# A change to a kernel

A Trainium2 kernel in Tile. Each change is traced through the code before it is run; then its result is given, and at the end why.

## The inputs

From the reference program:

~~~python
kernel_name = 'mk_adj_resnorm_d4_adj_128_b6d986'
~~~

The reference program's inputs, by name, type and shape:

~~~text
x: float32 [16, 1024, 128]
adj: float32 [16, 1024, 1024]
nodemask: bool [16, 1024]
L0_gnn_Wv: float32 [128, 128]
L0_gnn_bv: float32 [128]
L0_gnn_Wk: float32 [128, 128]
L0_gnn_bk: float32 [128]
L0_gnn_Wq: float32 [128, 128]
L0_gnn_bq: float32 [128]
L1_gnn_W: float32 [256, 128]
L1_gnn_b: float32 [128]
L2_gnn_W1: float32 [128, 256]
L2_gnn_b1: float32 [256]
L2_gnn_W2: float32 [256, 128]
L2_gnn_b2: float32 [128]
L2_gnn_eps: float32 [1]
L3_gnn_Wr1: float32 [128, 128]
L3_gnn_Wx1: float32 [128, 128]
L3_gnn_b1: float32 [128]
L3_gnn_g1: float32 [128]
L3_gnn_be1: float32 [128]
L3_gnn_Wr2: float32 [128, 128]
L3_gnn_Wx2: float32 [128, 128]
L3_gnn_b2: float32 [128]
L3_gnn_g2: float32 [128]
L3_gnn_be2: float32 [128]
L3_gnn_Wr3: float32 [128, 128]
L3_gnn_Wx3: float32 [128, 128]
L3_gnn_b3: float32 [128]
L3_gnn_g3: float32 [128]
L3_gnn_be3: float32 [128]
L3_gnn_Wl: float32 [384, 128]
L3_gnn_bl: float32 [128]
~~~

## The kernel

This version passes the check below.

~~~python
from contextlib import ExitStack
import numpy as np
import concourse.bass as bass
from concourse import mybir
from concourse._compat import with_exitstack
from concourse.masks import make_identity
F32 = mybir.dt.float32
F32R = mybir.dt.float32r
BF = mybir.dt.bfloat16
F8 = mybir.dt.float8e4
U8 = mybir.dt.uint8
AF = mybir.ActivationFunctionType
ALU = mybir.AluOpType
PSUM = bass.MemoryType.PSUM
DRAM = bass.MemoryType.DRAM
B, N, D, H2 = 16, 1024, 128, 256
P = 128
T = N // P
GS = 7
CH = 126
GC = CH // GS
NG = -(-N // GS)
TG = 21
R, G = 32, 4
K, Q = N // R, B // G
FAR = 2.0**16
LOWEST = -(2.0**100)
MAGIC = 2.0**23
CLAMP_HI = 90000000000000.0
PENALTY = 2.0**100
LN_EPS = 1e-5
def subset_tables():
    s = np.arange(P)
    lit = np.zeros((CH, GC, P), np.float32)
    for j in range(CH):
        lit[j, j // GS] = np.where((s >> (j % GS)) & 1, 1.0, -1.0)
    size = sum((s >> k) & 1 for k in range(GS))
    return lit, (1.0 - size).astype(np.float32).reshape(P, 1)
@with_exitstack
def tile_graph_layers(ctx: ExitStack, tc, a, out):
    nc = tc.nc
    x, adj, adjT = a["x"], a["adj"], a["adjT"]
    halves = (slice(0, 512), slice(512, 1024))
    consts = ctx.enter_context(tc.tile_pool(name="consts", bufs=1))
    dram = ctx.enter_context(tc.tile_pool(name="dram", bufs=1, space=DRAM))
    small = ctx.enter_context(tc.tile_pool(name="small", bufs=3))
    psum = ctx.enter_context(tc.tile_pool(name="psum", bufs=2, space=PSUM))
    def wide(name, tag="wide", bufs=2):
        return psum.tile([P, N], F32, tag=tag, name=name, bufs=bufs)
    def bank(name, dtype=F32):
        return psum.tile([P, 2048 // (2 if dtype == BF else 4)], dtype, tag="bank", name=name, bufs=2)
    ident = consts.tile([P, P], F32, name="ident")
    make_identity(nc, ident)
    ident_b = consts.tile([P, P], BF, name="ident_b")
    make_identity(nc, ident_b)
    penalty = consts.tile([P, P], BF, name="penalty")
    nc.vector.tensor_scalar_mul(penalty, ident, PENALTY)
    ones = consts.tile([P, P], F32, name="ones")
    nc.vector.memset(ones, 1.0)
    ones_b = consts.tile([P, P], BF, name="ones_b")
    nc.vector.memset(ones_b, 1.0)
    mhalf = consts.tile([P, T], F32, name="mhalf")
    nc.vector.memset(mhalf, -0.5)
    lit = consts.tile([CH, GC, P], F8, name="lit")
    nc.gpsimd.dma_start(out=lit, in_=a["lit"])
    one_less = consts.tile([P, 1], F32, name="one_less")
    nc.sync.dma_start(out=one_less, in_=a["one_less"])
    def weight(name, shape=(P, P), how=None, pool=consts):
        t = pool.tile(list(shape), F32, name="w_" + name)
        src = a[name] if how is None else a[name].rearrange(how[0], **how[1])
        nc.scalar.dma_start(out=t, in_=src)
        return t
    def column(name, n=1, pool=consts):
        return weight(name, (P, n), ("(c p) -> p c", {"p": P}), pool)
    def row(name, pool=consts):
        return weight(name, (1, P), ("(o f) -> o f", {"o": 1}), pool)
    WqT, WkT, WvT = (weight(f"L0_gnn_W{c}T") for c in "qkv")
    bq, bk, bv = column("L0_gnn_bq"), column("L0_gnn_bk"), row("L0_gnn_bv")
    W01 = weight("L1_gnn_W", (P, 2, P), ("(c p) o -> p c o", {"p": P}))
    b01 = column("L1_gnn_b")
    Wd = consts.tile([P, P], F32, name="Wd")
    nc.vector.tensor_sub(Wd, W01[:, 0, :], W01[:, 1, :])
    W1, b1 = weight("L2_gnn_W1", (P, H2)), column("L2_gnn_b1", 2)
    W2 = weight("L2_gnn_W2", (P, 2, P), ("(c p) o -> p c o", {"p": P}))
    b2 = row("L2_gnn_b2")
    eps1 = consts.tile([P, 1], F32, name="eps1")
    nc.scalar.dma_start(out=eps1, in_=a["L2_gnn_eps"].partition_broadcast(P))
    nc.vector.tensor_scalar_add(eps1, eps1, 1.0)
    half_mask = consts.tile([B, N], F32, name="half_mask")
    nc.gpsimd.dma_start(out=half_mask, in_=a["nodemask"])
    nm = consts.tile([P, T, B], F32, name="nm")
    pm = bank("pm")
    for t in range(T):
        nc.tensor.transpose(pm[:, t * B:(t + 1) * B], half_mask[:, t * P:(t + 1) * P], ident[:B, :B])
    nc.vector.tensor_copy(nm.rearrange("p t b -> p (t b)"), pm[:, :T * B])
    nc.vector.tensor_scalar(half_mask, half_mask, 0.5, None, op0=ALU.mult)
    half_rows = consts.tile([P, K, Q], F32, name="half_rows")
    for b in range(B):
        q, g = divmod(b, G)
        nc.gpsimd.dma_start(out=half_rows[g * R:(g + 1) * R, :, q],
                            in_=a["nodemask"][b].rearrange("(k r) -> r k", r=R))
    nc.vector.tensor_scalar(half_rows, half_rows, 0.5, None, op0=ALU.mult)
    of_graph = consts.tile([P, G], F32, name="of_graph")
    nc.vector.tensor_reduce(of_graph, ident.rearrange("p (g r) -> p g r", g=G), axis=mybir.AxisListType.X, op=ALU.add)
    above = consts.tile([P, Q, R], BF, name="above")
    nc.vector.memset(above, 1.0)
    running = consts.tile([P, Q, R], BF, name="running")
    nc.vector.memset(running, 1.0)
    nc.vector.memset(running[:, :, 0:1], 0.0)
    for g in range(G):
        nc.gpsimd.affine_select(out=above[g * R:(g + 1) * R], in_=above[g * R:(g + 1) * R], pattern=[[0, Q], [1, R]],
                                compare_op=ALU.is_gt, fill=0.0, base=0, channel_multiplier=-1)
    of_row = consts.tile([P, R], F32, name="of_row")
    nc.vector.tensor_reduce(of_row, ident.rearrange("p (g r) -> p r g", g=G), axis=mybir.AxisListType.X, op=ALU.add)
    X = {}
    x3 = [dram.tile([P, T, D], F32, name=f"x3_{b}") for b in range(B)]
    removed = dram.tile([K, P, Q, N], BF, name="removed")
    removed_T = dram.tile([K, P, Q, N], BF, name="removed_T")
    def transposed(dst, src):
        for h in range(2):
            p = bank("ptr")
            for t in range(4):
                nc.tensor.transpose(p[:, t * P:(t + 1) * P], src[:, 4 * h + t, :], ident)
            nc.scalar.copy(dst[:, halves[h]], p)
    def product(lhsT, rhs, name):
        p = wide(name)
        for s in halves:
            nc.tensor.matmul(p[:, s], lhsT, rhs[:, s], start=True, stop=True)
        return p
    def layernorm(dst, src):
        st = small.tile([P, T, 6], F32, name="ln_st")
        for t in range(T):
            nc.vector.bn_stats(out=st[:, t, :], in_=src[:, t, :])
        mv = small.tile([P, 4, T], F32, name="ln_mv")
        mean, apart, var, rs = (mv[:, i, :] for i in range(4))
        gp = nc.gpsimd
        gp.tensor_add(mean, st[:, :, 1], st[:, :, 4])
        gp.tensor_sub(apart, st[:, :, 1], st[:, :, 4])
        gp.tensor_scalar(mean, mean, -0.5, 0.0, op0=ALU.mult, op1=ALU.add)
        gp.tensor_mul(apart, apart, apart)
        gp.tensor_add(var, st[:, :, 2], st[:, :, 5])
        gp.tensor_scalar(var, var, 1.0 / D, LN_EPS, op0=ALU.mult, op1=ALU.add)
        gp.tensor_scalar(apart, apart, 0.25, 0.0, op0=ALU.mult, op1=ALU.add)
        gp.tensor_add(var, var, apart)
        gp.tensor_tensor(rs, var, mhalf, op=ALU.pow)
        gp.tensor_mul(mean, mean, rs)
        for t in range(T):
            gp.tensor_scalar(dst[:, t, :], src[:, t, :], rs[:, t:t + 1], mean[:, t:t + 1],
                             op0=ALU.mult, op1=ALU.add)
    def split(pool, src, left):
        parts = [pool.tile([P, T, D], BF, name=f"part{k}") for k in range(3)]
        for k in range(3):
            nc.scalar.copy(parts[k], left if k else src)
            if k < 2:
                nc.vector.tensor_sub(left, left if k else src, parts[k])
        return parts
    def aggregate(parts, m, name):
        p = wide(name)
        for s in halves:
            for c in range(T):
                for k in range(3):
                    nc.tensor.matmul(p[:, s], parts[k][:, c, :], m[:, c, s],
                                     start=(c == 0 and k == 0), stop=(c == T - 1 and k == 2))
        return p
    def layers_012():
        apool = es.enter_context(tc.tile_pool(name="apool", bufs=1))
        w4 = es.enter_context(tc.tile_pool(name="w4", bufs=1))
        dil = es.enter_context(tc.tile_pool(name="dil", bufs=1))
        w2 = es.enter_context(tc.tile_pool(name="w2", bufs=1))
        def attention(b, An):
            xT = w4.tile([P, N], F32, name="xT")
            transposed(xT, X[b])
            qT = w4.tile([P, N], F32, name="qT")
            kT = w4.tile([P, N], F32, name="kT")
            for w, bias, dst in ((WqT, bq, qT), (WkT, bk, kT)):
                nc.scalar.activation(dst, product(w, xT, "pqk"), AF.Relu, bias=bias)
            nc.gpsimd.tensor_scalar(kT, kT, -1.0, 0.0, op0=ALU.mult, op1=ALU.add)
            v = w4.tile([P, T, D], F32, name="v")
            pv = wide("pv").rearrange("p (t d) -> p t d", d=D)
            for t in range(T):
                nc.tensor.matmul(pv[:, t, :], xT[:, t * P:(t + 1) * P], WvT, start=True, stop=False)
                nc.tensor.matmul(pv[:, t, :], ones[0:1, :], bv, start=False, stop=True)
            nc.scalar.activation(v, pv, AF.Relu)
            yield
            y = w4.tile([P, T, D], F32, name="y")
            for t in range(T):
                off = w4.tile([P, N], BF, name="off", tag="pen")
                nc.scalar.activation(off, An[:, t, :], AF.Identity, bias=ones[:, 0:1], scale=-1.0)
                psc = wide("psc")
                for s in halves:
                    nc.tensor.matmul(psc[:, s], qT[:, t * P:(t + 1) * P], kT[:, s], start=True, stop=False)
                    nc.tensor.matmul(psc[:, s], penalty, off[:, s], start=False, stop=True)
                e = w4.tile([P, N], F32, name="e", bufs=2)
                top = small.tile([P, 1], F32, name="top")
                nc.vector.tensor_scalar(e, psc, -CLAMP_HI, None, op0=ALU.max, op1=ALU.min, accum_out=top)
                total = small.tile([P, 1], F32, name="total")
                nc.scalar.activation(e, e, AF.Exp, bias=top, scale=-1.0, accum_out=total)
                eT = w4.tile([P, T, P], F32, name="eT")
                for h in range(2):
                    p = bank("pe")
                    for c in range(4):
                        nc.tensor.transpose(p[:, c * P:(c + 1) * P],
                                            e[:, (4 * h + c) * P:(4 * h + c + 1) * P], ident)
                    nc.scalar.copy(eT[:, 4 * h:4 * h + 4, :].rearrange("p c i -> p (c i)"), p)
                pav = bank("pav")
                for c in range(T):
                    nc.tensor.matmul(pav[:, :D], eT[:, c, :], v[:, c, :], start=(c == 0), stop=(c == T - 1))
                share = small.tile([P, 1], F32, name="share")
                nc.vector.reciprocal(share, total)
                nc.vector.scalar_tensor_tensor(y[:, t, :], pav[:, :D], share, X[b][:, t, :],
                                               op0=ALU.mult, op1=ALU.add)
                yield
            layernorm(X[b], y)
        def project(b):
            xT = w4.tile([P, N], F32, name="xT1")
            transposed(xT, X[b])
            q = w4.tile([P, NG * GS], F32, name="q", bufs=2)
            nc.scalar.copy(q[:, :N], product(W01[:, 1, :], xT, "pq"))
            nc.vector.memset(q[:, N:], LOWEST)
            p = w4.tile([P, N], F32, name="p", bufs=2)
            nc.scalar.activation(p, product(Wd, xT, "pp"), AF.Identity, bias=b01)
            return q, p
        last = done = None
        def look_up(g, best, parts, hot):
            pg = wide("pg")
            for s in halves:
                for k, part in enumerate(parts):
                    nc.tensor.matmul(pg[:, s], part, hot[:, s], start=(k == 0), stop=(k == 1))
            if g == 0:
                return nc.vector.tensor_copy(best, pg).ins
            return nc.vector.tensor_max(best, best, pg).ins
        def max_conv(b, q, p, AT, between):
            nonlocal last, done
            qg = q.rearrange("o (g s) -> o g s", s=GS)
            best = w4.tile([P, N], F32, name="best", bufs=2)
            for g0 in range(0, NG, TG):
                sub = w2.tile([P, TG, P], F32, name="sub")
                nc.vector.memset(sub[:, :, 0:1], LOWEST)
                for k in range(GS):
                    n = 1 << k
                    nc.vector.tensor_max(sub[:, :, n:2 * n], sub[:, :, 0:n],
                                         qg[:, g0:g0 + TG, k:k + 1].to_broadcast([P, TG, n]))
                for g in range(g0, g0 + TG):
                    at = (g - g0) % 3
                    if at == 0:
                        pt = bank("pt")
                        for k in range(3):
                            nc.tensor.transpose(pt[:, k * P:(k + 1) * P], sub[:, g - g0 + k, :], ident)
                        high = w2.tile([P, 3 * P], F32R, name="high", bufs=2)
                        nc.scalar.copy(high, pt[:, :3 * P])
                        low = w2.tile([P, 3 * P], F32R, name="low", bufs=2)
                        nc.vector.tensor_sub(low, pt[:, :3 * P], high.bitcast(F32))
                    c, r = divmod(g, GC)
                    hot = w2.tile([P, N], F32R, name="hot", bufs=2)
                    for s in halves:
                        pm = psum.tile([P, 512], F32, tag="subset", name="pm", bufs=2)
                        nc.tensor.matmul(pm, lit[:, r, :], AT[c][:, s], start=True, stop=True)
                        nc.scalar.activation(hot[:, s], pm, AF.Relu, bias=one_less)
                    if last is not None:
                        done = look_up(*last)
                    last = g, best, [t[:, at * P:(at + 1) * P] for t in (high, low)], hot
                    between(g, done)
            return best
        def finish(b, best, p):
            nonlocal last
            if last is not None and last[1] is best:
                look_up(*last)
                last = None
            nc.vector.tensor_add(best, best, p)
            nc.scalar.activation(best, best, AF.Relu)
            y = w4.tile([P, T, D], F32, name="y1", tag="xT1")
            for h in range(2):
                pt = bank("ph")
                for t in range(4):
                    nc.tensor.transpose(pt[:, t * P:(t + 1) * P],
                                        best[:, (4 * h + t) * P:(4 * h + t + 1) * P], ident)
                nc.vector.tensor_add(y[:, 4 * h:4 * h + 4, :], X[b][:, 4 * h:4 * h + 4, :],
                                     pt.rearrange("p (t d) -> p t d", d=D))
            layernorm(X[b], y)
        def gin(b, An):
            xT = w4.tile([P, N], F32, name="xT")
            transposed(xT, X[b])
            parts = split(w2, X[b], w4.tile([P, T, D], F32, name="left", tag="e", bufs=2))
            yield
            pa = aggregate(parts, An, "pa")
            hT = w4.tile([P, N], F32, name="hT", tag="pen")
            nc.vector.scalar_tensor_tensor(hT, xT, eps1, pa, op0=ALU.mult, op1=ALU.add)
            yield
            zT = []
            for k, name in ((0, "qT"), (1, "kT")):
                z = w4.tile([P, N], F32, name=name)
                nc.scalar.activation(z, product(W1[:, k * P:(k + 1) * P], hT, "pz"), AF.Relu, bias=b1[:, k:k + 1])
                zT.append(z)
                yield
            py = wide("py").rearrange("p (t d) -> p t d", d=D)
            y = w4.tile([P, T, D], F32, name="y")
            for t in range(T):
                nc.tensor.matmul(py[:, t, :], ones[0:1, :], b2, start=True, stop=False)
                for k in range(2):
                    nc.tensor.matmul(py[:, t, :], zT[k][:, t * P:(t + 1) * P], W2[:, k, :],
                                     start=False, stop=(k == 1))
                nc.vector.scalar_tensor_tensor(y[:, t, :], py[:, t, :], nm[:, t, b:b + 1], X[b][:, t, :],
                                               op0=ALU.mult, op1=ALU.add)
            yield
            layernorm(X[b], y)
            nc.sync.dma_start(out=x3[b], in_=X[b])
        def dilation():
            adj_q = adj.rearrange("(q g) n m -> g n q m", g=G)
            axis = mybir.AxisListType.X
            hit = dil.tile([B, R, R], BF, name="hit")
            nc.gpsimd.memset(hit, 0.0)
            def load(k):
                own = slice(k * R, (k + 1) * R)
                E = dil.tile([P, Q, N], U8, name="E", bufs=2)
                for g in range(G):
                    nc.gpsimd.dma_start(out=E[g * R:(g + 1) * R], in_=adj_q[g, own])
                gone_T = None
                if k > 1:
                    gone_T = dil.tile([P, Q, N], BF, name="gone_T")
                    for q in range(Q):
                        nc.sync.dma_start(out=gone_T[:, q, :(k - 1) * R],
                                          in_=removed_T[k, :, q, :(k - 1) * R])
                counts = dil.tile([P, 5, Q], F32, name="counts", bufs=2)
                nc.gpsimd.memset(counts, 0.0)
                V = dil.tile([B, R, R], BF, name="V", bufs=2)
                return E, V, gone_T, counts
            def prepare(k, E, V, gone_T, counts):
                own = slice(k * R, (k + 1) * R)
                square = dil.tile([P, Q, R], BF, name="square")
                nc.vector.tensor_copy(square, E[:, :, own])
                square_T = dil.tile([P, Q, R], BF, name="square_T")
                nc.vector.transpose(square_T.rearrange("p q m -> p (q m)"), square.rearrange("p q m -> p (q m)"))
                upper = dil.tile([P, Q, R], BF, name="upper")
                nc.vector.tensor_mul(upper, square, above)
                nc.vector.tensor_reduce(counts[:, 3, :], square, axis=axis, op=ALU.add)
                yield
                U = dil.tile([P, Q, R], BF, name="U")
                nc.vector.tensor_tensor_scan(U.rearrange("p q m -> p (q m)"), running.rearrange("p q m -> p (q m)"),
                                             upper.rearrange("p q m -> p (q m)"), 0.0, op0=ALU.mult, op1=ALU.add)
                nc.vector.tensor_copy(counts[:, 4, :], U[:, :, R - 1])
                nc.vector.tensor_sub(counts[:, 3, :], counts[:, 3, :], counts[:, 4, :])
                nc.vector.tensor_mul(upper, upper, square_T)
                far = dil.tile([P, Q, R], F32, name="far")
                nc.vector.scalar_tensor_tensor(far, U, FAR, upper, op0=ALU.add, op1=ALU.mult)
                Vp = dil.tile([P, Q, R], BF, name="Vp")
                nc.vector.tensor_scalar(Vp, far, -1.0, FAR, op0=ALU.mult, op1=ALU.add)
                Vd = dram.tile([B, R, R], BF, name=f"above{k}")
                for g in range(G):
                    nc.sync.dma_start(out=Vd.rearrange("(q g) n m -> g n q m", g=G)[g], in_=Vp[g * R:(g + 1) * R])
                nc.sync.dma_start(out=V, in_=Vd)
                yield
                for q in range(Q):
                    if k > 1:
                        nc.vector.scalar_tensor_tensor(
                            E[:, q, :(k - 1) * R], E[:, q, :(k - 1) * R], 1.0, gone_T[:, q, :(k - 1) * R],
                            op0=ALU.mult, op1=ALU.is_gt, accum_out=counts[:, 0, q:q + 1])
                    if k < K - 1:
                        junk = dil.tile([P, N], U8, name="junk")
                        nc.scalar.activation(junk[:, :N - (k + 1) * R], E[:, q, (k + 1) * R:], AF.Copy,
                                             accum_out=counts[:, 1, q:q + 1])
                    yield
            now, last_T = load(0), None
            for _ in prepare(0, *now):
                pass
            for k in range(K):
                E, V, _, counts = now
                own = slice(k * R, (k + 1) * R)
                if k:
                    prev = slice((k - 1) * R, k * R)
                    nc.vector.tensor_tensor(E[:, :, prev], E[:, :, prev], last_T[:, :, 0, :], op=ALU.is_gt)
                    nc.vector.tensor_reduce(counts[:, 2, :], E[:, :, prev], axis=axis, op=ALU.add)
                spread = dil.tile([P, 5, Q, G], F32, name="spread")
                nc.vector.tensor_mul(spread, counts.unsqueeze(3).to_broadcast([P, 5, Q, G]),
                                     of_graph.unsqueeze(1).unsqueeze(1).to_broadcast([P, 5, Q, G]))
                p = bank("pc")
                for c, slots in enumerate(((0, 2, 3), (1, 4))):
                    for i in slots:
                        nc.tensor.matmul(p[:B, c * R:(c + 1) * R], spread[:, i].rearrange("p q g -> p (q g)"), of_row,
                                         start=(i == slots[0]), stop=(i == slots[-1]))
                yield 1
                low = dil.tile([B, R], F32, name="low_counts")
                nc.vector.tensor_copy(low, p[:B, 0:R])
                rest = dil.tile([B, R], F32, name="rest")
                nc.vector.scalar_tensor_tensor(rest, p[:B, R:2 * R], 0.5, half_mask[:, own], op0=ALU.add, op1=ALU.mult)
                if k + 1 < K:
                    following = load(k + 1)
                    ahead = prepare(k + 1, *following)
                yield 1
                gp = nc.gpsimd
                for n in range(R - 1):
                    if n % 4 == 3 and k + 1 < K:
                        next(ahead, None)
                    m = slice(k * R + n, k * R + n + 1)
                    mine = low[:, n:n + 1]
                    sc = small.tile([B, 6], F32, name="sc")
                    half, sf, none, at, to = (sc[:, i:i + 1] for i in range(5))
                    gp.tensor_scalar(half, mine, half_mask[:, m], rest[:, n:n + 1], op0=ALU.mult, op1=ALU.add)
                    gp.tensor_scalar(sf, half, MAGIC, -MAGIC, op0=ALU.add, op1=ALU.add)
                    gp.tensor_scalar(sf, half, 5.5, sf, op0=ALU.is_gt, op1=ALU.mult)
                    gp.tensor_scalar(none, half, 1.0, FAR, op0=ALU.is_le, op1=ALU.mult)
                    gp.tensor_sub(at, mine, sf)
                    gp.tensor_scalar(to, at, sf, none, op0=ALU.subtract, op1=ALU.subtract)
                    last = small.tile([B, R], F32, name="last_rank")
                    gp.tensor_scalar(hit[:, n, n + 1:], V[:, n, n + 1:], at, None, op0=ALU.is_equal)
                    gp.tensor_scalar(last[:, n + 1:], V[:, n, n + 1:], to, None, op0=ALU.is_le)
                    gp.tensor_add(hit[:, n, n + 1:], hit[:, n, n + 1:], last[:, n + 1:])
                    gp.tensor_sub(low[:, n + 1:], low[:, n + 1:], hit[:, n, n + 1:])
                    yield 1.6
                hit_d = dram.tile([B, R, R], BF, name=f"hit{k}")
                nc.sync.dma_start(out=hit_d, in_=hit)
                hit_p = dil.tile([P, Q, R], BF, name="hit_p")
                for g in range(G):
                    nc.sync.dma_start(out=hit_p[g * R:(g + 1) * R],
                                      in_=hit_d.rearrange("(q g) n m -> g n q m", g=G)[g])
                yield B * NG / K - 61.1
                hit_T = dil.tile([P, Q, R], BF, name="hit_T")
                nc.vector.transpose(hit_T.rearrange("p q m -> p (q m)"), hit_p.rearrange("p q m -> p (q m)"))
                nc.vector.tensor_tensor(E[:, :, own], E[:, :, own], hit_T, op=ALU.is_gt)
                nc.vector.tensor_reduce(counts[:, 3, :], E[:, :, own], axis=axis, op=ALU.add)
                num = dil.tile([P, Q], F32, name="num")
                nc.vector.tensor_reduce(num, counts[:, 0:4, :].rearrange("p s q -> p q s"), axis=axis, op=ALU.add)
                yield 1
                half = dil.tile([P, Q], F32, name="half")
                nc.vector.scalar_tensor_tensor(half, num, 0.5, half_rows[:, k, :], op0=ALU.add, op1=ALU.mult)
                sf = dil.tile([P, Q], F32, name="sf")
                nc.vector.tensor_scalar(sf, half, MAGIC, -MAGIC, op0=ALU.add, op1=ALU.add)
                scale = dil.tile([P, Q], F32, name="scale")
                nc.vector.tensor_scalar(scale, half, 5.5, None, op0=ALU.is_gt)
                nc.vector.tensor_mul(sf, sf, scale)
                centre = dil.tile([P, Q], F32, name="centre")
                nc.vector.tensor_scalar_mul(centre, sf, -1.5)
                width = dil.tile([P, Q], F32, name="width")
                nc.vector.tensor_scalar(width, half, 1.0, -1.0, op0=ALU.is_gt, op1=ALU.add)
                nc.vector.scalar_tensor_tensor(width, sf, 0.5, width, op0=ALU.mult, op1=ALU.add)
                after = K - 1 - k
                if after:
                    last_T = dil.tile([P, Q, after, R], BF, name="last_T")
                yield 1
                ranks = [None] * Q
                for q in range(Q + 1):
                    if q < Q:
                        rank = ranks[q] = dil.tile([P, N], F32, name="rank", bufs=2)
                        nc.vector.tensor_tensor_scan(rank, E[:, q, :], E[:, q, :], 0.0, op0=ALU.add, op1=ALU.max)
                        nc.scalar.activation(rank, rank, AF.Abs, bias=centre[:, q:q + 1], scale=scale[:, q:q + 1])
                    if q:
                        gone = dil.tile([P, N], BF, name="gone", bufs=2)
                        nc.vector.scalar_tensor_tensor(gone, ranks[q - 1], width[:, q - 1:q], E[:, q - 1, :],
                                                       op0=ALU.is_equal, op1=ALU.mult)
                        nc.sync.dma_start(out=removed[k, :, q - 1, :], in_=gone)
                        if after:
                            nc.vector.transpose(last_T[:, q - 1].rearrange("p k r -> p (k r)"),
                                                gone[:, (k + 1) * R:])
                            if after > 1:
                                nc.sync.dma_start(out=removed_T[k + 2:, :, q - 1, own].rearrange("k p r -> p k r"),
                                                  in_=last_T[:, q - 1, 1:, :])
                    yield 1.5
                if after:
                    now = following
        def load_x(b):
            X[b] = apool.tile([P, T, D], F32, name="X", bufs=3)
            nc.sync.dma_start(out=X[b], in_=x[b].rearrange("(t p) d -> p t d", p=P))
        def load_rows(b):
            An = apool.tile([P, T, N], F8, name="An", bufs=2)
            nc.gpsimd.dma_start(out=An, in_=adj[b].rearrange("(t p) m -> p t m", p=P))
            return An
        def load_columns(b):
            AT = []
            for c in range(T + 1):
                rows = min(CH, N - c * CH)
                t = apool.tile([CH, N], F8, name="AT", bufs=2 * T + 2)
                if rows < CH:
                    nc.gpsimd.memset(t, 0.0)
                nc.gpsimd.dma_start(out=t[:rows], in_=adjT[b, c * CH:c * CH + rows])
                AT.append(t)
            return AT
        dilate = dilation()
        due = 0.0
        def behind(ins, start):
            for i in nc.cur_bb.bb.instructions[start:]:
                tc.add_manual_dep(i, ins.name, mybir.DependencyInfo(
                    mybir.DependencyClass.NoSync, mybir.DependencyReason.SCHED_ONLY), reason="pace")
        def others(b):
            if b:
                finish(b - 1, *ended[b - 1])
                yield 3
                for _ in gin(b - 1, An.pop(b - 1)):
                    yield 3
            if b + 1 < B:
                load_x(b + 1)
                An[b + 1] = load_rows(b + 1)
                AT[b + 1] = load_columns(b + 1)
                yield 6
                for _ in attention(b + 1, An[b + 1]):
                    yield 9
                qp[b + 1] = project(b + 1)
            yield NG
        load_x(0)
        An, AT, qp, ended = {0: load_rows(0)}, {0: load_columns(0)}, {}, {}
        for _ in attention(0, An[0]):
            pass
        qp[0] = project(0)
        for b in range(B):
            rest, turn = others(b), 0
            def between(g, ins):
                nonlocal due, turn
                while due <= b * NG + g:
                    start = len(nc.cur_bb.bb.instructions)
                    due += next(dilate, B * NG)
                    if ins is not None:
                        behind(ins, start)
                while turn <= g:
                    turn += next(rest)
            q, p = qp.pop(b)
            ended[b] = max_conv(b, q, p, AT.pop(b), between), p
            for _ in rest:
                pass
        finish(B - 1, *ended[B - 1])
        for rest in (gin(B - 1, An[B - 1]), dilate):
            for _ in rest:
                pass
    with ExitStack() as es:
        layers_012()
    xpool = ctx.enter_context(tc.tile_pool(name="xpool", bufs=1))
    sb = ctx.enter_context(tc.tile_pool(name="sb", bufs=1))
    kept = [dram.tile([P, T, N], F8, name=f"kept{b}") for b in range(B)]
    around = [dram.tile([P, N], F32, name=f"around{b}") for b in range(B)]
    hidden = [[dram.tile([P, N], F32, name=f"hidden{l}_{b}") for b in range(B)] for l in range(2)]
    degree = [dram.tile([N], F32, name=f"degree{b}") for b in range(B)]
    share = [dram.tile([N], F32, name=f"share{b}") for b in range(B)]
    there = [dram.tile([N], BF, name=f"there{b}") for b in range(B)]
    Wr, Wx, bs, gs, bes = ([f(f"L3_gnn_{w}{l}", pool=xpool) for l in (1, 2, 3)] for w, f in (
        ("Wr", weight), ("Wx", weight), ("b", column), ("g", column), ("be", column)))
    Wl = weight("L3_gnn_Wl", (P, 3, P), ("(c p) o -> p c o", {"p": P}), xpool)
    bl = column("L3_gnn_bl", pool=xpool)
    R3 = [xpool.tile([P, N], F32, name=f"r{b}") for b in range(B)]
    def rows_bank(name):
        return psum.tile([P, 4, D], F32, tag="subset", name=name, bufs=2)
    def load_edges(b):
        gone = sb.tile([P, T, N], F8, name="gone_all")
        q, g = divmod(b, G)
        rows = removed[:, g * R:(g + 1) * R, q, :].rearrange("(c k) r i -> k r c i", c=T)
        for k in range(P // R):
            nc.gpsimd.dma_start(out=gone[k * R:(k + 1) * R], in_=rows[k])
        near = sb.tile([P, T, N], F8, name="near", bufs=2)
        nc.gpsimd.dma_start(out=near, in_=adjT[b].rearrange("(c p) i -> p c i", p=P))
        return gone, near
    def edges(b):
        gone, near = load_edges(b)
        for c in range(T):
            for h, s in enumerate(halves):
                p = bank("pgone")
                nc.tensor.matmul(p, ident_b, gone[:, c, s], start=True, stop=False)
                for t in range(4):
                    nc.tensor.matmul(p[:, t * P:(t + 1) * P], gone[:, 4 * h + t, c * P:(c + 1) * P], ident_b,
                                     start=False, stop=(t == 3))
                nc.vector.tensor_tensor(near[:, c, s], near[:, c, s], p, op=ALU.is_gt, saturate=False)
        nc.sync.dma_start(out=kept[b], in_=near)
        deg = sb.tile([1, N], F32, name="deg", tag="sq", bufs=2)
        for s in halves:
            p = bank("pdeg")
            for c in range(T):
                nc.tensor.matmul(p, ones_b, near[:, c, s], start=(c == 0), stop=(c == T - 1))
            nc.scalar.copy(deg[:, s], p[0:1, :])
        nc.sync.dma_start(out=degree[b], in_=deg)
        d = sb.tile([T, P], F32, name="deg_t")
        nc.sync.dma_start(out=d, in_=degree[b].rearrange("(t i) -> t i", t=T))
        z = sb.tile([T, P], BF, name="there_t")
        nc.vector.tensor_scalar_min(z, d, 1.0)
        nc.sync.dma_start(out=there[b].rearrange("(t i) -> t i", t=T), in_=z)
        nc.vector.tensor_scalar_max(d, d, 1.0)
        nc.vector.reciprocal(d, d)
        nc.sync.dma_start(out=share[b].rearrange("(t i) -> t i", t=T), in_=d)
        return near
    def load_share(b):
        part = sb.tile([P, N], F32, name="share")
        nc.sync.dma_start(out=part, in_=share[b].partition_broadcast(P))
        return part
    def expanded(near):
        m = []
        for c in range(T):
            m.append(sb.tile([P, N], F32R, name="m", bufs=10))
            nc.scalar.copy(m[c], near[:, c, :])
        return m
    def convolve(src, m, part):
        high = sb.tile([P, T, D], F32R, name="high3")
        nc.scalar.copy(high, src)
        low = sb.tile([P, T, D], F32R, name="low3")
        nc.vector.tensor_sub(low, src, high.bitcast(F32))
        pa = wide("pagg")
        for c in range(T):
            for k, piece in enumerate((high, low)):
                for s in halves:
                    nc.tensor.matmul(pa[:, s], piece[:, c, :], m[c][:, s],
                                     start=(c == 0 and k == 0), stop=(c == T - 1 and k == 1))
        u = sb.tile([P, N], F32, name="u")
        nc.vector.tensor_mul(u, pa, part)
        return u
    def sage(b, u, h, z, weights):
        wr, wx, bias, extra = weights
        po = wide("po")
        for s in halves:
            nc.tensor.matmul(po[:, s], wx, h[:, s], start=True, stop=False)
            if extra is not None:
                nc.tensor.matmul(po[:, s], extra, z[:, s], start=False, stop=False)
            nc.tensor.matmul(po[:, s], wr, u[:, s], start=False, stop=True)
        o = sb.tile([P, N], F32, name="o", tag="sq", bufs=2)
        nc.scalar.activation(o, po, AF.Identity, bias=bias)
        r = sb.tile([P, T, D], F32, name="r_rows", bufs=2)
        n = small.tile([P, T], F32, name="length")
        rows = []
        for h in range(2):
            p = rows_bank("rows")
            for t in range(4):
                nc.tensor.transpose(p[:, t, :], o[:, (4 * h + t) * P:(4 * h + t + 1) * P], ident)
            sq = sb.tile([P, 4, D], F32, name="sq_rows", bufs=2)
            nc.scalar.activation(sq, p, AF.Square)
            nc.vector.tensor_reduce(n[:, 4 * h:4 * h + 4], sq, axis=mybir.AxisListType.X, op=ALU.add)
            rows.append(p)
        nc.vector.tensor_scalar_max(n, n, 1e-24)
        nc.gpsimd.tensor_tensor(n, n, mhalf, op=ALU.pow)
        nc.gpsimd.tensor_mul(n, n, nm[:, :, b])
        for h in range(2):
            q = slice(4 * h, 4 * h + 4)
            nc.vector.scalar_tensor_tensor(r[:, q, :], rows[h], 0.0, n[:, q].unsqueeze(2).to_broadcast([P, 4, D]),
                                           op0=ALU.max, op1=ALU.mult)
        return r
    def columns(b, r, stats):
        for h in range(2):
            p = bank("phid")
            for t in range(4):
                nc.tensor.transpose(p[:, t * P:(t + 1) * P], r[:, 4 * h + t, :], ident)
            nc.scalar.copy(R3[b][:, halves[h]], p)
            nc.vector.bn_stats(out=stats[:, 2 * b + h, :], in_=p)
    def in_rows(p):
        left = sb.tile([3, P], F32, name="left3")
        nc.vector.tensor_copy(left, p[:3, :P])
        e = sb.tile([3, P], BF, name="extra", bufs=2)
        nc.vector.memset(e, 0.0)
        for i in range(3):
            part = sb.tile([3, P], BF, name="part3")
            nc.vector.tensor_copy(part, left)
            if i < 2:
                nc.vector.tensor_sub(left, left, part)
            nc.vector.scalar_tensor_tensor(e, part, ident[:3, i:i + 1], e, op0=ALU.mult, op1=ALU.add)
        return e
    scaled = [None] * 3
    pl = xpool.tile([P, 1], F32, name="out_bias")
    nc.vector.tensor_copy(pl, bl)
    def batchnorm(l, stats):
        mv = sb.tile([P, 2], F32, name="mv")
        nc.vector.bn_aggr(out=mv, in_=stats.rearrange("p c s -> p (c s)"))
        st = sb.tile([P, 2], F32, name="st")
        scale, shift = st[:, 0:1], st[:, 1:2]
        nc.gpsimd.tensor_scalar(scale, mv[:, 1:2], 1e-5, None, op0=ALU.add)
        nc.gpsimd.tensor_tensor(scale, scale, mhalf[:, 0:1], op=ALU.pow)
        nc.vector.tensor_mul(scale, scale, gs[l])
        nc.vector.tensor_mul(shift, mv[:, 0:1], scale)
        nc.vector.tensor_sub(shift, bes[l], shift)
        scaled[l] = xpool.tile([P, P], F32, name=f"Wl_s{l}")
        wr = wx = bias = extra = None
        if l < 2:
            wr = sb.tile([P, P], F32, name="Wr_s", bufs=2)
            nc.vector.tensor_scalar_mul(wr, Wr[l + 1], scale)
            wx = sb.tile([P, P], F32, name="Wx_s", bufs=2)
            nc.vector.tensor_scalar_mul(wx, Wx[l + 1], scale)
            p = bank("pshift")
            nc.tensor.matmul(p[:, 0:1], Wx[l + 1], shift, start=True, stop=True)
            bias = sb.tile([P, 1], F32, name="bias_s", bufs=2)
            nc.vector.tensor_add(bias, bs[l + 1], p[:, 0:1])
            shifts = sb.tile([P, P], F32, name="shifts")
            nc.vector.tensor_scalar_mul(shifts, ones, shift)
            p = bank("pshift")
            nc.tensor.matmul(p[:, :P], shifts, Wr[l + 1], start=True, stop=True)
            extra = in_rows(p)
        nc.vector.tensor_scalar_mul(scaled[l], Wl[:, l, :], scale)
        p = bank("pshift")
        nc.tensor.matmul(p[:, 0:1], Wl[:, l, :], shift, start=True, stop=True)
        nc.vector.tensor_add(pl, pl, p[:, 0:1])
        return wr, wx, bias, extra
    def pass_on(b, l, r, m, part, stats):
        columns(b, r, stats)
        nc.sync.dma_start(out=hidden[l][b], in_=R3[b])
        nc.sync.dma_start(out=around[b], in_=convolve(r, m, part))
    stats = sb.tile([P, 2 * B, 6], F32, name="stats", bufs=2)
    weights = Wr[0], Wx[0], bs[0], None
    near = {b: edges(b) for b in range(2)}
    for b in range(B):
        x0 = sb.tile([P, T, D], F32, name="h", bufs=2)
        nc.sync.dma_start(out=x0, in_=x3[b])
        part = load_share(b)
        m = expanded(near.pop(b))
        transposed(R3[b], x0)
        r = sage(b, convolve(x0, m, part), R3[b], None, weights)
        pass_on(b, 0, r, m, part, stats)
        if b + 2 < B:
            near[b + 2] = edges(b + 2)
    def second(b):
        u = sb.tile([P, N], F32, name="h", bufs=2)
        nc.sync.dma_start(out=u, in_=around[b])
        z = sb.tile([3, N], BF, name="there", bufs=2)
        nc.sync.dma_start(out=z, in_=there[b].partition_broadcast(3))
        return sage(b, u, R3[b], z, weights)
    weights = batchnorm(0, stats)
    stats = sb.tile([P, 2 * B, 6], F32, name="stats", bufs=2)
    r = second(0)
    for b in range(B):
        near = sb.tile([P, T, N], F8, name="near", bufs=2)
        nc.sync.dma_start(out=near, in_=kept[b])
        part = load_share(b)
        following = second(b + 1) if b + 1 < B else None
        pass_on(b, 1, r, expanded(near), part, stats)
        r = following
    weights = batchnorm(1, stats)
    stats = sb.tile([P, 2 * B, 6], F32, name="stats", bufs=2)
    r = second(0)
    for b in range(B):
        following = second(b + 1) if b + 1 < B else None
        columns(b, r, stats)
        r = following
    batchnorm(2, stats)
    def summed(b):
        hs = []
        for l in range(2):
            r = sb.tile([P, N], F32, name=("high3", "m")[l], bufs=(1, 10)[l])
            nc.sync.dma_start(out=r, in_=hidden[l][b])
            hs.append(r)
        p = wide("pl")
        for s in halves:
            for l, r in enumerate((*hs, R3[b])):
                nc.tensor.matmul(p[:, s], scaled[l], r[:, s], start=(l == 0), stop=(l == 2))
        o = sb.tile([P, N], F32, name="o", tag="sq", bufs=2)
        nc.scalar.activation(o, p, AF.Identity, bias=pl)
        return o
    o = summed(0)
    for b in range(B):
        following = summed(b + 1) if b + 1 < B else None
        xb = sb.tile([P, T, D], F32, name="h", bufs=2)
        nc.sync.dma_start(out=xb, in_=x3[b])
        for h in range(2):
            p = rows_bank("pback")
            for t in range(4):
                nc.tensor.transpose(p[:, t, :], o[:, (4 * h + t) * P:(4 * h + t + 1) * P], ident)
            for t in range(4):
                nc.vector.scalar_tensor_tensor(xb[:, 4 * h + t, :], p[:, t, :], nm[:, 4 * h + t, b:b + 1],
                                               xb[:, 4 * h + t, :], op0=ALU.mult, op1=ALU.add)
        layernorm(xb, xb)
        nc.sync.dma_start(out=out[b].rearrange("(t p) d -> p t d", p=P), in_=xb)
        o = following
def kernel(**inputs):
    import concourse.bacc as _bacc
    import concourse.tile as _tile
    from concourse.bass_utils import run_bass_kernel_spmd as _run
    given = {n: np.asarray(v) for n, v in inputs.items()}
    given["adjT"] = given["adj"].transpose(0, 2, 1)
    for c in "qkv":
        given[f"L0_gnn_W{c}T"] = given.pop(f"L0_gnn_W{c}").T
    given["lit"], given["one_less"] = subset_tables()
    nc = _bacc.Bacc("TRN2", target_bir_lowering=False, num_devices=1)
    arrays, aps = {}, {}
    for name, v in given.items():
        v = np.ascontiguousarray(v)
        arrays[f"in_{name}_dram"] = v
        aps[name] = nc.dram_tensor(f"in_{name}_dram", v.shape, mybir.dt.from_np(v.dtype), kind="ExternalInput").ap()
    out = nc.dram_tensor("out_0_dram", (B, N, D), F32, kind="ExternalOutput").ap()
    with _tile.TileContext(nc) as tc:
        tile_graph_layers(tc, aps, out)
    r = _run(nc, [arrays], core_ids=[0])
    return r.results[0]["out_0_dram"]
~~~

## The check

Each version is built for the chip and then run in the instruction-level simulator with its race detector on. The run must end, and the outputs must be finite and agree with the reference within bounds. A version can fail by a data race, a semaphore race, a deadlock, NaN or inf, wrong values, a read of memory that it has not written, or a refusal by the build. The simulator fills memory that was never written with NaN and refuses most reads of bytes that still belong to an earlier tile. Tile gives a tile its slot at its first write; tiles of one tag take their slots in the order in which the code first writes them, while other ready work may be reordered; a deadlock over slots is found when the kernel is built.

## Change 1, to the kernel above

~~~diff
--- before.py
+++ after.py
@@ -17,9 +17,9 @@
 P = 128
 T = N // P
 GS = 7
-CH = 126
-GC = CH // GS
 NG = -(-N // GS)
+CG = 16
+NC = -(-NG // CG)
 TG = 21
 R, G = 32, 4
 K, Q = N // R, B // G
@@ -31,11 +31,18 @@
 LN_EPS = 1e-5
 def subset_tables():
     s = np.arange(P)
-    lit = np.zeros((CH, GC, P), np.float32)
-    for j in range(CH):
-        lit[j, j // GS] = np.where((s >> (j % GS)) & 1, 1.0, -1.0)
+    lit = np.zeros((4, 32, 4, P), np.float32)
+    for k in range(GS):
+        for r in range(4):
+            lit[:, GS * r + k, r] = np.where((s >> k) & 1, 1.0, -1.0)
     size = sum((s >> k) & 1 for k in range(GS))
-    return lit, (1.0 - size).astype(np.float32).reshape(P, 1)
+    return lit.reshape(P, 4, P), (1.0 - size).astype(np.float32).reshape(P, 1)
+def in_groups(adjT):
+    cols = np.zeros((B, NC * CG * GS, N), adjT.dtype)
+    cols[:, :N] = adjT
+    g = np.zeros((B, NC, 4, 32, N), adjT.dtype)
+    g[:, :, :, :4 * GS] = cols.reshape(B, NC, 4, 4, GS, N).transpose(0, 1, 3, 2, 4, 5).reshape(B, NC, 4, 4 * GS, N)
+    return g.reshape(B, NC, P, N)
 @with_exitstack
 def tile_graph_layers(ctx: ExitStack, tc, a, out):
     nc = tc.nc
@@ -48,7 +55,9 @@
     def wide(name, tag="wide", bufs=2):
         return psum.tile([P, N], F32, tag=tag, name=name, bufs=bufs)
     def bank(name, dtype=F32):
-        return psum.tile([P, 2048 // (2 if dtype == BF else 4)], dtype, tag="bank", name=name, bufs=2)
+        return psum.tile([P, 2048 // (2 if dtype == BF else 4)], dtype, tag="bank", name=name, bufs=4)
+    def single(name):
+        return bank(name)
     ident = consts.tile([P, P], F32, name="ident")
     make_identity(nc, ident)
     ident_b = consts.tile([P, P], BF, name="ident_b")
@@ -61,7 +70,7 @@
     nc.vector.memset(ones_b, 1.0)
     mhalf = consts.tile([P, T], F32, name="mhalf")
     nc.vector.memset(mhalf, -0.5)
-    lit = consts.tile([CH, GC, P], F8, name="lit")
+    lit = consts.tile([P, 4, P], BF, name="lit")
     nc.gpsimd.dma_start(out=lit, in_=a["lit"])
     one_less = consts.tile([P, 1], F32, name="one_less")
     nc.sync.dma_start(out=one_less, in_=a["one_less"])
@@ -86,6 +95,23 @@
     eps1 = consts.tile([P, 1], F32, name="eps1")
     nc.scalar.dma_start(out=eps1, in_=a["L2_gnn_eps"].partition_broadcast(P))
     nc.vector.tensor_scalar_add(eps1, eps1, 1.0)
+    def in_three(v):
+        p = bank("p3")
+        nc.tensor.matmul(p[:, :P], ones[0:1, :], v, start=True, stop=True)
+        left = consts.tile([3, P], F32, name="left_b")
+        nc.vector.tensor_copy(left, p[:3, :P])
+        e = consts.tile([3, 4, P], BF, name="bias3")
+        nc.vector.memset(e, 0.0)
+        for i in range(3):
+            part = consts.tile([3, P], BF, name="part_b")
+            nc.vector.tensor_copy(part, left)
+            if i < 2:
+                nc.vector.tensor_sub(left, left, part)
+            nc.vector.scalar_tensor_tensor(e[:, 0, :], part, ident[:3, i:i + 1], e[:, 0, :], op0=ALU.mult, op1=ALU.add)
+        for i in range(1, 4):
+            nc.vector.tensor_copy(e[:, i, :], e[:, 0, :])
+        return e
+    bv3, b23 = in_three(bv), in_three(b2)
     half_mask = consts.tile([B, N], F32, name="half_mask")
     nc.gpsimd.dma_start(out=half_mask, in_=a["nodemask"])
     nm = consts.tile([P, T, B], F32, name="nm")
@@ -177,9 +203,10 @@
             nc.gpsimd.tensor_scalar(kT, kT, -1.0, 0.0, op0=ALU.mult, op1=ALU.add)
             v = w4.tile([P, T, D], F32, name="v")
             pv = wide("pv").rearrange("p (t d) -> p t d", d=D)
+            for t in range(0, T, 4):
+                nc.tensor.matmul(pv[:, t:t + 4, :], ones_b[:3, :], bv3, start=True, stop=False)
             for t in range(T):
-                nc.tensor.matmul(pv[:, t, :], xT[:, t * P:(t + 1) * P], WvT, start=True, stop=False)
-                nc.tensor.matmul(pv[:, t, :], ones[0:1, :], bv, start=False, stop=True)
+                nc.tensor.matmul(pv[:, t, :], xT[:, t * P:(t + 1) * P], WvT, start=False, stop=(t % 4 == 3))
             nc.scalar.activation(v, pv, AF.Relu)
             yield
             y = w4.tile([P, T, D], F32, name="y")
@@ -250,12 +277,21 @@
                         nc.scalar.copy(high, pt[:, :3 * P])
                         low = w2.tile([P, 3 * P], F32R, name="low", bufs=2)
                         nc.vector.tensor_sub(low, pt[:, :3 * P], high.bitcast(F32))
-                    c, r = divmod(g, GC)
-                    hot = w2.tile([P, N], F32R, name="hot", bufs=2)
-                    for s in halves:
-                        pm = psum.tile([P, 512], F32, tag="subset", name="pm", bufs=2)
-                        nc.tensor.matmul(pm, lit[:, r, :], AT[c][:, s], start=True, stop=True)
-                        nc.scalar.activation(hot[:, s], pm, AF.Relu, bias=one_less)
+                    if g % CG == 0:
+                        load_columns(b * NC + g // CG + 2)
+                    if g % 2 == 0:
+                        two = range(g, min(g + 2, NG))
+                        hots = [w2.tile([P, N], F32R, name="hot", bufs=4) for _ in two]
+                        for s in halves:
+                            pms = []
+                            for e in two:
+                                c, r = divmod(e, CG)
+                                r, own = r // 4, slice(e % 4 * 32, e % 4 * 32 + 32)
+                                pms.append(single("pm"))
+                                nc.tensor.matmul(pms[-1], lit[own, r, :], AT[b * NC + c][own, s], start=True, stop=True)
+                            for pm, hot in zip(pms, hots):
+                                nc.scalar.activation(hot[:, s], pm, AF.Relu, bias=one_less)
+                    hot = hots[g % 2]
                     if last is not None:
                         done = look_up(*last)
                     last = g, best, [t[:, at * P:(at + 1) * P] for t in (high, low)], hot
@@ -294,11 +330,12 @@
                 yield
             py = wide("py").rearrange("p (t d) -> p t d", d=D)
             y = w4.tile([P, T, D], F32, name="y")
+            for t in range(0, T, 4):
+                nc.tensor.matmul(py[:, t:t + 4, :], ones_b[:3, :], b23, start=True, stop=False)
             for t in range(T):
-                nc.tensor.matmul(py[:, t, :], ones[0:1, :], b2, start=True, stop=False)
                 for k in range(2):
                     nc.tensor.matmul(py[:, t, :], zT[k][:, t * P:(t + 1) * P], W2[:, k, :],
-                                     start=False, stop=(k == 1))
+                                     start=False, stop=(k == 1 and t % 4 == 3))
                 nc.vector.scalar_tensor_tensor(y[:, t, :], py[:, t, :], nm[:, t, b:b + 1], X[b][:, t, :],
                                                op0=ALU.mult, op1=ALU.add)
             yield
@@ -463,16 +500,10 @@
             An = apool.tile([P, T, N], F8, name="An", bufs=2)
             nc.gpsimd.dma_start(out=An, in_=adj[b].rearrange("(t p) m -> p t m", p=P))
             return An
-        def load_columns(b):
-            AT = []
-            for c in range(T + 1):
-                rows = min(CH, N - c * CH)
-                t = apool.tile([CH, N], F8, name="AT", bufs=2 * T + 2)
-                if rows < CH:
-                    nc.gpsimd.memset(t, 0.0)
-                nc.gpsimd.dma_start(out=t[:rows], in_=adjT[b, c * CH:c * CH + rows])
-                AT.append(t)
-            return AT
+        def load_columns(at):
+            if at < B * NC:
+                AT[at] = apool.tile([P, N], BF, name="AT", bufs=4)
+                nc.gpsimd.dma_start(out=AT[at], in_=a["adjG"][at // NC, at % NC])
         dilate = dilation()
         due = 0.0
         def behind(ins, start):
@@ -488,14 +519,15 @@
             if b + 1 < B:
                 load_x(b + 1)
                 An[b + 1] = load_rows(b + 1)
-                AT[b + 1] = load_columns(b + 1)
                 yield 6
                 for _ in attention(b + 1, An[b + 1]):
                     yield 9
                 qp[b + 1] = project(b + 1)
             yield NG
         load_x(0)
-        An, AT, qp, ended = {0: load_rows(0)}, {0: load_columns(0)}, {}, {}
+        An, AT, qp, ended = {0: load_rows(0)}, {}, {}, {}
+        for at in range(2):
+            load_columns(at)
         for _ in attention(0, An[0]):
             pass
         qp[0] = project(0)
@@ -511,7 +543,7 @@
                 while turn <= g:
                     turn += next(rest)
             q, p = qp.pop(b)
-            ended[b] = max_conv(b, q, p, AT.pop(b), between), p
+            ended[b] = max_conv(b, q, p, AT, between), p
             for _ in rest:
                 pass
         finish(B - 1, *ended[B - 1])
@@ -534,7 +566,7 @@
     bl = column("L3_gnn_bl", pool=xpool)
     R3 = [xpool.tile([P, N], F32, name=f"r{b}") for b in range(B)]
     def rows_bank(name):
-        return psum.tile([P, 4, D], F32, tag="subset", name=name, bufs=2)
+        return psum.tile([P, 4, D], F32, tag="bank", name=name, bufs=4)
     def load_edges(b):
         gone = sb.tile([P, T, N], F8, name="gone_all")
         q, g = divmod(b, G)
@@ -754,6 +786,7 @@
     given["adjT"] = given["adj"].transpose(0, 2, 1)
     for c in "qkv":
         given[f"L0_gnn_W{c}T"] = given.pop(f"L0_gnn_W{c}").T
+    given["adjG"] = in_groups(given["adjT"])
     given["lit"], given["one_less"] = subset_tables()
     nc = _bacc.Bacc("TRN2", target_bir_lowering=False, num_devices=1)
     arrays, aps = {}, {}
~~~

### Trace

**1. Diff, hunk by hunk.**
- Constants: `CH`, `GC` go; `CG = 16` and `NC = -(-NG // CG)` come.
- `subset_tables` and `in_groups`: new host layouts for `lit` and `adjG`.
- `bank`: tag "bank" goes from 2 to 4 buffers; `single` is an alias.
- `lit`: now [P, 4, P] bf16.
- `in_three`: makes `bv3` and `b23` from consts tiles `left_b`, `bias3`, `part_b` and a PSUM bank.
- Attention `pv` and gin `py`: one 512-column bias matmul per bank, then accumulation.
- `max_conv`: groups go in pairs, 32-row matmuls, `hot` with 4 buffers, streamed `AT`.
- `load_columns`: one [P, N] bf16 tile per call, tag "AT", 4 buffers.
- `rows_bank`: moves to tag "bank".
- - Driver: `AT` is now a dict keyed by chunk, with two preloads.

**2. Host layout.** NG = 147, so NC = 10 and `cols` has 1120 rows. The reshape axes are (B, chunk, r, j, s, N), and the transpose swaps r and j. Group e therefore sits in chunk e//16, at partitions 32·(e%4) + 7·((e%16)//4) + s. The kernel takes `r // 4` of the remainder and `e % 4 * 32`. For e = 0 that is chunk 0, partitions 0–6. For e = 77 it is chunk 4, remainder 13, r = 3, own 32–63, active rows 53–59. For e = 146 it is chunk 9, remainder 2, r = 0, own 64–95. `lit` is nonzero at `GS * r + k` in each 32-row block, and rows 28–31 are zero on both sides. Every padded byte is written by the host, so the layouts agree.

**3. PSUM space.** "wide" takes 2 × 2 banks and "bank" 4 × 1. No printed user of "subset" is left after `rows_bank`. The sum is 8 banks, exactly what exists.

**4. Row-tiled matmuls.** Could two row tiles hit one bank together? Within a pair, e = 0 uses rows 0–31 and e = 1 rows 32–63. Each calls `pms.append(single("pm"))`, and both tiles are live until the activations, so they lie in different banks. The later reuse of a slot waits for its activation. Starts 0/32/64/96 are the legal ones in the Trainium skill's "TensorE: Matmul & The Clock Gate". Both operands start on the same partition.

**5. `hot` and the tail.** At g = 0, `hots` takes two slots; at g = 2, two more, while `last` still holds group 1. At g = 4 the slots of groups 0 and 1 are wanted; their look-ups were traced at g = 1 and g = 2. At g = 146, `two` holds one entry and `hots[0]` is the one chosen. No stale tile is used.

**6. `AT` stream.** Chunks 0 and 1 are preloaded. At g = 0 chunk 2 is loaded; at g = 144 of graph 0 the call is 9 + 2 = 11, chunk 1 of graph 1. Chunk 10 came at g = 128. At most three are in demand against four slots. `if at < B * NC` guards the end.

**7. `pv` bias.** `ones_b[:3, :]` by `bv3` [3, 4, 128] fills 512 columns, one bank, with start=True. The eight 128-column matmuls then add with start=False. t = 0..3 lie in bank 0 and 4..7 in bank 1, each bank started once. The three bf16 parts in rows 0..2 sum to the bias through the ones. Values hold.

**8. `py` bias.** For t = 0 the vector read comes before the stop at t = 3. Is it a partial sum? Column block t has its bias and both k products by then. The skill's PSUM page allows a synchronised read in the middle of a group and gives `last_mm` no effect. Tile orders same-bank accesses of two engines. Whether the simulator objects to an open group is not shown.

**9. Space.** `AT` falls from 18 × 1 KiB to 4 × 2 KiB per partition, `hot` grows by 8 KiB, `lit` shrinks, and the bias tiles add under 3 KiB. Growth is negligible.

**10. Slots of `in_three`.** The pool is `consts = ... bufs=1`. The function contains `e = consts.tile([3, 4, P], BF, name="bias3")` with no tag and no bufs, and it is called twice: `bv3, b23 = in_three(bv), in_three(b2)`. Do the two results share one slot? The sharing key must be the given name. `weight` creates its weights through one variable `t`, by default in this same pool; keyed by variable, those long-lived weights would already fight over one slot. They differ only in `name="w_" + name`. Reuse by name is also deliberate, as in `name=("high3", "m")[l]`. So both `bias3` tiles have one key and one slot.

**11. Who frees it?** The first `bias3` (`bv3`) takes the slot at `nc.vector.memset(e, 0.0)` in the first call. Its release depends on all its accessors, the last being the `pv` matmuls of attention(15). The second `bias3` (`b23`) is first written by the second call's memset, which needs that release.

**12. Can attention(15) run without `b23`?** Its input `X[15]` has tag "X" with 3 slots. `X[3]` needs the slot of `X[0]`, whose later readers and writers include gin(0): the `y` update reads it, `layernorm(X[b], y)` rewrites it, and the x3 store reads it. gin(0)'s `py` matmul reads `b23`. Thus `b23` memset → release of `bv3` → attention(15) → `X[15]` → ... → attention(3) → `X[3]` → release of `X[0]` → gin(0) → `b23`. The cycle is closed by data and slots, whichever way ready work is reordered.

**13. `left_b` and `part_b`.** These also repeat with one buffer, but each one's last reader is inside its own pass of the loop or call. They rotate harmlessly.

**14. Weighing.** The layouts, banks, `AT` and `hot` rotations close. The mid-group read in `py` is at most a doubt and would be met only in execution. The shared `bias3` slot is certain on every schedule and is met while slots are assigned. The forecast is that the build finds a deadlock at the second `bias3`.

Verdict before the run: it deadlocks (chance of passing: 4 in 100).

### Result

The version deadlocked.

~~~text
DeadlockException: Deadlock detected!
Tile bias3_141 (needed by I-142, InstMemset from kernel.py::104) is waiting for a slot of tag 'bias3' (without tag= or offset=, a tile's tag is its name) of pool 'consts' (bufs=1); all of that tag's slots are held by bias3_121.
Tile X_9038 (needed by I-9039, InstDMACopy from kernel.py::498) is waiting for a slot of tag 'X' (without tag= or offset=, a tile's tag is its name) of pool 'apool' (bufs=3); all of that tag's slots are held by X_232, X_5096, X_708.
Tile part_b_147 (needed by I-148, InstTensorCopy from kernel.py::107) is waiting for a slot of tag 'part_b' (without tag= or offset=, a tile's tag is its name) of pool 'consts' (bufs=1); all of that tag's slots are held by part_b_143.
Tile An_9040 (needed by I-9041, InstDMACopy from kernel.py::501) is waiting for a slot of tag 'An' (without tag= or offset=, a tile's tag is its name) of pool 'apool' (bufs=2); all of that tag's slots are held by An_5098, An_710.
Tile AT_5910 (needed by I-5911, InstDMACopy from kernel.py::506) is waiting for a slot of tag 'AT' (without tag= or offset=, a tile's tag is its name) of pool 'apool' (bufs=4); all of that tag's slots are held by AT_4354, AT_4426, AT_4987, AT_5442.
Tile off_5763 (needed by I-5764, InstActivation from kernel.py::215) is waiting for a slot of tag 'pen' of pool 'w4' (bufs=1); all of that tag's slots are held by off_5494.
Tile sub_5714 (needed by I-5715, InstMemset from kernel.py::265) is waiting for a slot of tag 'sub' (without tag= or offset=, a tile's tag is its name) of pool 'w2' (bufs=1); all of that tag's slots are held by sub_5141.
Tile hot_5036 (needed by I-5042, InstActivation from kernel.py::293) is waiting for a slot of tag 'hot' (without tag= or offset=, a tile's tag is its name) of pool 'w2' (bufs=4); all of that tag's slots are held by hot_4887, hot_4989, hot_4990, hot_5035.
[cut]
~~~

## Trying a fix

Steps 10 to 12 found this: `bias3_141`, needed by I-142, is the second call's tile, and `bias3_121` is `bv3`. The `part_b_147` and `X_9038` waits follow from it. A repair must supply two slots; `left_b` and `part_b` may keep one. The list is cut.

~~~diff
--- before.py
+++ after.py
@@ -101,5 +101,5 @@
         left = consts.tile([3, P], F32, name="left_b")
         nc.vector.tensor_copy(left, p[:3, :P])
-        e = consts.tile([3, 4, P], BF, name="bias3")
+        e = consts.tile([3, 4, P], BF, name="bias3", bufs=2)
         nc.vector.memset(e, 0.0)
         for i in range(3):
~~~

With two slots for two calls, `b23` no longer waits for `bv3`, so gin(0) can run and `X[0]` can be released. The added slot costs 1 KiB per partition, while `AT` shrank by 10 KiB and `hot` grew by 8 KiB. The `hot`, `AT` and bank rotations close when recounted. The doubt left is the `py` read before its stop at `t % 4 == 3`, which only the run reaches; it is ordered and complete in value. Chance of passing: 85 in 100.

The patched version stopped with an error in the simulator.

~~~text
RuntimeError: Attempt to read from psum tensor py_4959 but that data is in the middle of an accumulation group. 
~~~

### A second try, on top of the first

The first fault is gone: no slot wait is reported, and the run now executes as far as gin. The first forecast had left this second fault as a doubt. The bias matmul opens one group over four column blocks of a `py` bank with start=True. Change 1 set `stop=(k == 1 and t % 4 == 3)`, so the group closes only at t = 3 or 7. The `scalar_tensor_tensor` sits in the same loop and reads `py[:, t, :]` after two products, so t = 0 is read with six of the bank's eight product matmuls outstanding. That is the group the message names for `py_4959`. This repair puts the reads behind the stop. `pv` and `pgone` already read after it, although their last matmul writes only one block. A second loop over t for the vector work keeps the wide bias matmul.

~~~diff
--- before.py
+++ after.py
@@ -337,4 +337,5 @@
                     nc.tensor.matmul(py[:, t, :], zT[k][:, t * P:(t + 1) * P], W2[:, k, :],
                                      start=False, stop=(k == 1 and t % 4 == 3))
+            for t in range(T):
                 nc.vector.scalar_tensor_tensor(y[:, t, :], py[:, t, :], nm[:, t, b:b + 1], X[b][:, t, :],
                                                op0=ALU.mult, op1=ALU.add)
~~~

All eight reads of `py` now follow both banks' stops in program order, and Tile orders a vector read behind earlier TensorE writes to its bank. `pv`, with the same start and stop shape, is read in attention(0) before the failing point, so that form is accepted. No tile, slot or byte is added, and the values are unchanged. Later phases of the changed kernel, with `rows_bank` now sharing the four slots of "bank", have not run yet; their rotations close on recount. Chance of passing: 90 in 100.

The patched version passed the check.

The run confirms that the two edits together pass the check; it was not run on a chip. The second `bias3` slot cures the deadlock. The later reads only quiet the simulator's refusal of the open group; the values read are the same. Given up is the interleaving of vector reads with the matmuls of one `py` bank, an order that the values did not need; the wide bias matmul stays. No other printed place needs mending. The other hunks passed only together, so none is proven alone.

## Why change 1 failed

Without `tag=` or `offset=` a tile's tag is its name, as the message states, so both calls of `in_three` draw on one slot in a `bufs=1` pool. Before the change these lines were protected because there was no such helper: `bv` and `b2` were separate tiles, each with its own name, and the bias matmuls read them directly.

The run after the first repair showed a second fault, which the deadlock had hidden. The simulator refuses a read of PSUM data while its accumulation group is open, even if the columns read are already complete. A group that one wide matmul opens over several column blocks stays open until the matmul with stop=True. Before the change each column block of `py` had its own start=True and its own stop, and the read came after that stop. The Trainium skill's page "PSUM — Partial Sum Buffer" says that the hardware allows a synchronised read in the middle of a group and that `last_mm` has no observable effect. By that page this second refusal is the simulator's rule and not a wrong value on the chip.

On a chip. The build stops while the instructions are being ordered, so no program exists and nothing reaches a chip.

The trace in hindsight. The forecast was right. Step 10 decided it: it took "the given name" as the sharing key, inferring this from `weight`, whose tiles all come from the variable `t`; the message confirms it. Steps 11 and 12 hold with it, and the held `X` tiles fit step 12. Step 13 fits too: `part_b_147` waits because the reader of `part_b_143` is stuck behind `bias3_141`.

Step 8 left open whether the simulator accepts the `py` read before the stop at t = 3. The first run could not settle it, since the build ended before any instruction ran. The next run did: the simulator refuses it. Step 14 called this at most a doubt that only execution would meet, and execution met it. The layout, bank and value findings of steps 2, 4 and 7 were not tested by the deadlocked build; the patched version, which keeps those lines, passed.

To carry over. When a helper that allocates from a `bufs=1` pool under a fixed name is called more than once, check whether an earlier result is still to be read after the later one is first written, and whether those reads depend on the later one. Long-lived results need distinct names or enough slots. When several accumulations are merged into one group per PSUM bank, move every read of that group's columns behind the group's stop, because the simulator refuses a read in an open group.
